# A change to a kernel

A Trainium2 kernel in raw Bass. Each change is traced through the code before it is run; then its result is given, and at the end why.

## The inputs

From the reference program:

~~~python
kernel_name = 'mk_adj_resnorm_d2_adj_r2_02f29c'
~~~

The reference program's inputs, by name, type and shape:

~~~text
x: float32 [4096, 256]
adj: float32 [4096, 4096]
L0_gnn_W: float32 [256, 256]
L0_gnn_b: float32 [256]
L1_gnn_ptr: int32 [33]
L1_gnn_Wq: float32 [256, 256]
L1_gnn_bq: float32 [256]
L1_gnn_Wk: float32 [256, 256]
L1_gnn_bk: float32 [256]
L1_gnn_Wv: float32 [256, 256]
L1_gnn_bv: float32 [256]
~~~

## The kernel

This version passes the check below. Parts that the changes do not touch are left out, as marked.

~~~python
import concourse.bass as bass
from concourse import mybir
from contextlib import ExitStack
def gnn_then_graph_attention(nc, x, adj, W0, b0, ptr, Wq, bq, Wk, bk, Wv, bv, out):
    F32, F32R, BF16, I32 = mybir.dt.float32, mybir.dt.float32r, mybir.dt.bfloat16, mybir.dt.int32
    ALU, ACT, AX = mybir.AluOpType, mybir.ActivationFunctionType, mybir.AxisListType
    P = 128
    N, F = x.shape
    NPTR = ptr.shape[0]
    GRAPH = 2048 // (NPTR - 1)
    KT = F // P
    RT = N // P
    ST = 8
    NS = RT // ST
    CW = 512
    NC = N // CW
# ... lines 17 to 38 left out
    def outside_count(s, n):
        return sum(has_outside(a, b) for a in range(NS) for b in range(NC) if (a, b) <= (s, n))
    ctx = ExitStack()
    with ctx:
# ... lines 43 to 51 left out
        degp = sb("degp", [P, RT, NS], F32)
# ... lines 53 to 96 left out
        b0b = adjb[:, 3, 6, 0:F]
        w0f = adjb[:, 3, 7, :].rearrange("p (k f) -> p k f", k=KT)
# ... lines 99 to 174 left out
        w0_loaded = sem("w0_loaded")
# ... lines 176 to 251 left out
        dense_deg_ready = sem("dense_deg_ready")
        small_deg_ready = sem("small_deg_ready")
        sums_done = sem("sums_done")
        d_res_pool = sem("d_res_pool")
        d_scaled = sem("d_scaled")
        xd_ps = sem("xd_ps")
        xd_hi_ready = sem("xd_hi_ready")
        xd_lo_ready = sem("xd_lo_ready")
        vd_ps = sem("vd_ps")
        vd_hi_ready = sem("vd_hi_ready")
        vd_lo_ready = sem("vd_lo_ready")
        vd_free = sem("vd_free")
        mout_step = sem("mout_step")
        mout_exp = sem("mout_exp")
        adjd_loaded = [sem(f"adjd_loaded{e}") for e in range(2)]
        sadj_loaded = sem("sadj_loaded")
        sadj_masked = sem("sadj_masked")
        t_ps = sem("t_ps")
        t_hi = sem("t_hi")
        t_lo = sem("t_lo")
        s_ps = sem("s_ps")
        scores = sem("scores")
        max_step = sem("max_step")
        probs = sem("probs")
        out_exp = sem("out_exp")
        z_step = sem("z_step")
        pt_ps = sem("pt_ps")
        pt_hi = sem("pt_hi")
        pt_lo = sem("pt_lo")
        pv_done = sem("pv_done")
        o_step = sem("o_step")
        res_d = sem("res_d")
        res_s = sem("res_s")
        bn_ready = sem("bn_ready")
        rstd_ready = sem("rstd_ready")
        normed = sem("normed")
        fin_free = sem("fin_free")
        stored = sem("stored")
        rs_ready = sem("rs_ready")
        rs_bn = sem("rs_bn")
        rs_rstd = sem("rs_rstd")
        xs_ready = sem("xs_ready")
        xs_kept = sem("xs_kept")
        xst_ps = sem("xst_ps")
        xst_hi_ready = sem("xst_hi_ready")
        xst_lo_ready = sem("xst_lo_ready")
        ts_ps = sem("ts_ps")
        ts_hi_ready = sem("ts_hi_ready")
        ts_lo_ready = sem("ts_lo_ready")
        vs_ps = sem("vs_ps")
        vs_hi_ready = sem("vs_hi_ready")
        vs_lo_ready = sem("vs_lo_ready")
        ss_ps = sem("ss_ps")
        sscores = sem("sscores")
        smax_step = sem("smax_step")
        sprobs = sem("sprobs")
        sout_exp = sem("sout_exp")
        sz_step = sem("sz_step")
        spt_ps = sem("spt_ps")
        spt_hi = sem("spt_hi")
        spt_lo = sem("spt_lo")
        spv_done = sem("spv_done")
        so_step = sem("so_step")
        block = ctx.enter_context(nc.Block())
        def hid_bank(g, q):
            return 4 + 2 * (g % 2) + q // 2, (q % 2) * F
        DG = DT // 4
        RSTD_GROUPS = ((0, 8), (8, 12), (12, 16))
        def dense_stat(e, name):
            at_, n = dict(z4=(0, 4), mx4=(4, 4), mx=(8, 1), m=(9, 1), bias=(10, 1), out=(11, 1), zs=(12, 1),
                          z=(13, 1), rz=(14, 1))[name]
            return tiny[:, 16 * e + at_:16 * e + at_ + n]
        def small_stat(name, u=None):
            at_ = 32 + 2 * ("mx", "t", "m", "bias", "dm", "out", "zs", "z", "rz").index(name)
            return tiny[:, at_:at_ + 2] if u is None else tiny[:, at_ + u:at_ + u + 1]
        rstd_d, shift_d = tiny[:, 50:66], tiny[:, 66:82]
        rstd_s, shift_s = tiny[:, 82:84], tiny[:, 84:86]
        rstd_r, shift_r = tiny[:, 86:90], tiny[:, 90:94]
        scratch = [[tiny[:, 94 + 24 * par + 8 * q:102 + 24 * par + 8 * q] for q in range(3)] for par in range(2)]
        mout, zout, cd, cs, lowest = rowc[:, 0:RT], rowc[:, RT:2 * RT], rowc[:, 64:80], rowc[:, 80:82], rowc[:, 96:96 + RT]
# ... lines 332 to 341 stand in the diff
                sp.dma_start(bq_in, bq.rearrange("(k p) -> p k", p=P)).then_inc(weights_loaded, 16)
                sp.dma_start(bk_in, bk.rearrange("(k p) -> p k", p=P)).then_inc(weights_loaded, 16)
                sp.dma_start(ptr_in, ptr[:, None]).then_inc(weights_loaded, 16)
            sp.dma_start(bvs[:], bv[None, :].to_broadcast((P, F))).then_inc(weights_loaded, 16)
            for s in range(NS):
                for n in range(NC):
                    k = NC * s + n
                    if k >= SLOTS:
                        before = divmod(k - SLOTS, NC)
                        sp.wait_ge(a_ready, k - SLOTS + 1)
                        if has_outside(*before):
                            sp.wait_ge(outside_done, outside_count(*before))
                    if k == SLOTS - 1:
                        sp.wait_ge(weights_split, 2)
                        sp.wait_ge(branch_ready, 1)
                    sp.dma_start(adjb[:, n % SLOTS], adj_chunks[BLOCKS[s], column_chunk(n)]).then_inc(slot_loaded[n % SLOTS], 16)
            sp.wait_ge(branch_ready, 1)
            flag = sp.value_load(irregular[0:1, 0:1], min_val=0, max_val=1)
            with sp.If(flag == 0):
                outside_all = outside_count(NS - 1, NC - 1)
                sp.wait_ge(outside_done, outside_all - 3)
                sp.dma_start(again, x_tiles[:, DT:RT, :]).then_inc(again_loaded, 16)
                sp.wait_ge(outside_done, outside_all - 2)
                sp.dma_start(xs_again[:], x_tiles[:, 0:DT, :]).then_inc(small_again_loaded, 16)
                sp.wait_ge(outside_done, outside_all)
                def load_dense(i, e):
                    sp.dma_start(adjd[:, e, :], adj_rows[i + DT, :, DT * P:N]).then_inc(adjd_loaded[e], 16)
                def load_small(m):
                    for u in range(2):
                        sp.dma_start(sadj[:, u, :], adj_blocks[2 * m + u, 2 * m + u]).then_inc(sadj_loaded, 16)
                def store(m):
                    sp.wait_ge(normed, 4 * m + 8)
                    sp.dma_start(out_pairs[m + PAIRS], fin[:, 0:2, :]).then_inc(stored, 16)
                    sp.dma_start(out_pairs[m], fin[:, 2:4, :]).then_inc(stored, 16)
                    sp.wait_ge(stored, 32 * m + 32)
                    sp.sem_inc(fin_free, 1)
                def body(m, first=False, last=False):
                    if not last:
                        sp.wait_ge(sadj_masked, m + 1)
                        load_small(m + 1)
                        for e in range(2):
                            sp.wait_ge(scores, 8 * m + 4 * e + 4)
                            load_dense(2 * m + 2 + e, e)
                    if not first:
                        store(m - 1)
                load_dense(0, 0)
                load_dense(1, 1)
                load_small(0)
                body(0, first=True)
                with sp.Fori(1, PAIRS - 1) as m:
                    body(m)
                body(PAIRS - 1, last=True)
                for rows, rows_of, count in ((out_pairs[PAIRS - 1], slice(2, 4), 4 * PAIRS + 2),
                                             (out_pairs[2 * PAIRS - 1], slice(0, 2), 4 * PAIRS + 4)):
                    sp.wait_ge(normed, count)
                    sp.dma_start(rows, fin[:, rows_of, :]).then_inc(stored, 16)
                sp.wait_ge(stored, 32 * PAIRS)
            with sp.Else():
                sp.wait_ge(mm_done, JT * NC * NS)
                sp.dma_start(xre[:], x_tiles).then_inc(xre_loaded, 16)
                sp.wait_ge(xn_ready, RT)
                sp.dma_start(wqf[:], Wq.rearrange("(k p) f -> p k f", p=P)).then_inc(g_loaded, 16)
                sp.dma_start(wkf[:], Wk.rearrange("(k p) f -> p k f", p=P)).then_inc(g_loaded, 16)
                sp.dma_start(wvf[:], Wv.rearrange("(k p) f -> p k f", p=P)).then_inc(g_loaded, 16)
                with nc.allow_non_contiguous_dma("two short columns"):
                    sp.dma_start(bqc[:], bq.rearrange("(k p) -> p k", p=P)).then_inc(g_loaded, 16)
                    sp.dma_start(bkc[:], bk.rearrange("(k p) -> p k", p=P)).then_inc(g_loaded, 16)
                sp.dma_start(gbv[:, 0:F], bv[None, :].to_broadcast((P, F))).then_inc(g_loaded, 16)
                sp.dma_start(ptri[0:NPTR, :], ptr[:, None]).then_inc(g_loaded, 16)
                with sp.Fori(0, RT) as i:
                    sp.wait_ge(g_max, i + 1)
                    sp.dma_start(adjr[:], adj_rows[i]).then_inc(g_adj, 16)
                    sp.wait_ge(g_fin, i + 2)
                    sp.dma_start(out_tiles[i], gfin[:]).then_inc(g_out, 16)
                    sp.wait_ge(g_out, 16 * i + 16)
                    sp.sem_inc(g_stored, 1)
        @block.gpsimd
        def _(pool):
            nc.gpsimd.memset(ident[:], 0.0).then_inc(ident_zeroed, 1)
            nc.gpsimd.memset(zerob[:], 0.0).then_inc(ident_zeroed, 1)
# ... lines 422 to 446 left out
            with pool.If(flag == 0):
# ... lines 448 to 489 left out
                pool.wait_ge(outside_done, outside_count(NS - 1, NC - 1))
# ... lines 491 to 523 left out
        def _(pe):
# ... lines 525 to 629 left out
            with pe.Fori(1, NS - 1) as s:
                row_block(s, clear_after(s))
            row_block(NS - 1, clear_after(NS - 1), last=True)
            pe.wait_ge(branch_ready, 1)
            flag = pe.value_load(irregular[0:1, 0:1], min_val=0, max_val=1)
            with pe.If(flag == 0):
# ... lines 636 to 765 left out
                for j in range(JT):
                    pe.wait_ge(at_ready[j], NC * NS)
                transpose_dense(0)
                transpose_dense(1)
                pe.wait_ge(acc_free, 4 * NS)
# ... lines 771 to 785 left out
            with pe.Else():
# ... lines 787 to 790 left out
                pe.wait_ge(acc_free, 4 * NS)
# ... lines 792 to 855 left out
        def _(act):
            act.wait_ge(w0_loaded, 32)
            nc.scalar.copy(w0_hi[:], w0f).then_inc(w0_split, 1)
# ... lines 859 to 878 left out
            def evacuate(s, n, j):
                k = NC * s + n
                act.wait_ge(t_done, JT * k + j + 1)
                if k >= 1:
                    act.wait_ge(mm_done, JT * (k - 1) + j + 1)
                nc.scalar.activation(at[:, j, :], ps[:, 4 + j, :].bitcast(BF16), ACT.Copy,
                                     accum_out=degp[:, JT * column_chunk(n) + j, s:s + 1]).then_inc(at_ready[j], 1)
# ... lines 886 to 908 left out
            for s in range(NS):
                for n in range(NC):
                    evacuate(s, n, 0)
                    outside(s, n, range(0, 3))
                    evacuate(s, n, 1)
                    if s >= 1 and n == 0:
                        evacuate(s, n, 2)
                        take_sums(s - 1)
                    outside(s, n, range(3, 6))
                    if not (s >= 1 and n == 0):
                        evacuate(s, n, 2)
# ... lines 920 to 922 left out
            with act.If(flag == 0):
# ... lines 924 to 929 left out
                def split_dense(g):
                    for k in range(KT):
                        act.wait_ge(xd_ps, 2 * g + k + 1)
                        nc.scalar.copy(xd_hi[:, k, g * CW:(g + 1) * CW], ps[:, 4 + 2 * (g % 2) + k, :]).then_inc(xd_hi_ready, 1)
                def value_dense(g):
                    for q in range(4):
                        t = 4 * g + q
                        act.wait_ge(vd_ps, t + 1)
                        nc.scalar.copy(vd[:, t, 0:F], ps[:, q, 0:F]).then_inc(vd_hi_ready, 1)
# ... lines 939 to 943 left out
                    last.then_inc(t_hi, 1)
                def pt_split(j, c):
                    act.wait_ge(pt_ps, 4 * j + c + 1)
                    nc.scalar.copy(ptd_hi[:, c % 2, :], ps[:, 4 + c % 2, :]).then_inc(pt_hi, 1)
                def exp_dense(i, e, c):
                    if c == 0:
                        act.wait_ge(max_step, 3 * i + 3)
                    cols = scd[:, e, c * CW:(c + 1) * CW]
                    nc.scalar.activation(cols, cols, ACT.Exp, bias=dense_stat(e, "bias"),
                                         accum_out=dense_stat(e, "z4")[:, c:c + 1]).then_inc(probs, 1)
                def exp_outside(i, e):
                    nc.scalar.activation(dense_stat(e, "out"), dense_stat(e, "m"), ACT.Exp, scale=-1.0,
                                         bias=mout[:, bass.ds(i + DT, 1)]).then_inc(out_exp, 1)
                def small_x(m):
                    act.wait_ge(rs_rstd, m + 1)
                    if not (isinstance(m, int) and m == 0):
                        act.wait_ge(xst_ps, m)
                    for u in range(2):
                        nc.scalar.activation(xs[:, u, :], rs[:, u, :], ACT.Identity, scale=rstd_s[:, u:u + 1],
                                             bias=shift_s[:, u:u + 1]).then_inc(xs_ready, 1)
                    for u in range(2):
                        nc.scalar.activation(y[:, 2 * m + u, :], rs[:, u, :], ACT.Identity, scale=rstd_s[:, u:u + 1],
                                             bias=shift_s[:, u:u + 1]).then_inc(xs_kept, 1)
                def small_pt_split(m):
                    act.wait_ge(spt_ps, m + 1)
                    nc.scalar.copy(pts_hi[:], ps[:, 1, 0:2 * P]).then_inc(spt_hi, 1)
                def small_split(m):
                    act.wait_ge(ts_ps, m + 1)
                    for f in range(KT):
                        last = nc.scalar.activation(ts_hi[:, f, :], ps[:, 1, f * 2 * P:(f + 1) * 2 * P], ACT.Identity,
                                                    bias=gv[:, f:f + 1])
                    last.then_inc(ts_hi_ready, 1)
                    for u in range(2):
                        act.wait_ge(vs_ps, 2 * m + u + 1)
                        nc.scalar.copy(vs_hi[:, u, :], ps[:, 2 + u, 0:F]).then_inc(vs_hi_ready, 1)
                def small_exp(m):
                    act.wait_ge(smax_step, 4 * m + 4)
                    for u in range(2):
                        nc.scalar.activation(sp_[:, u, :], sp_[:, u, :], ACT.Exp, scale=2.0, bias=small_stat("bias", u),
                                             accum_out=small_stat("zs", u)).then_inc(sprobs, 1)
                    nc.scalar.activation(small_stat("out"), small_stat("dm"), ACT.Exp).then_inc(sout_exp, 1)
                def normalise_results(m, results=range(4), count=1):
                    act.wait_ge(rstd_ready, m + count)
                    act.wait_ge(fin_free, m + 1)
                    for q in results:
                        nc.scalar.activation(fin[:, q, :], res[:, q, :], ACT.Identity, scale=rstd_r[:, q:q + 1],
                                             bias=shift_r[:, q:q + 1]).then_inc(normed, 1)
                def body(m, first=False, last=False):
                    if not first:
                        pt_split(2 * m - 1, 0)
                        pt_split(2 * m - 1, 1)
                        small_x(m)
                    act.wait_ge(xst_ps, m + 1)
                    nc.scalar.copy(xst_hi[:], ps[:, 0, :].rearrange("p (k w) -> p k w", k=KT)).then_inc(xst_hi_ready, 1)
                    exp_dense(2 * m, 0, 0)
                    exp_dense(2 * m, 0, 1)
                    if not first:
                        pt_split(2 * m - 1, 2)
                    exp_dense(2 * m, 0, 2)
                    exp_dense(2 * m, 0, 3)
                    exp_outside(2 * m, 0)
                    small_split(m)
                    if not first:
                        pt_split(2 * m - 1, 3)
                    pt_split(2 * m, 0)
                    pt_split(2 * m, 1)
                    if not first:
                        normalise_results(m - 1)
                    if not last:
                        split_t(m + 1)
                    exp_dense(2 * m + 1, 1, 0)
                    exp_dense(2 * m + 1, 1, 1)
                    pt_split(2 * m, 2)
                    exp_dense(2 * m + 1, 1, 2)
                    exp_dense(2 * m + 1, 1, 3)
                    pt_split(2 * m, 3)
                    small_exp(m)
                    exp_outside(2 * m + 1, 1)
                    small_pt_split(m)
                normalise_dense(1)
# ... lines 1024 to 1036 stand in the diff
                small_x(0)
                body(0, first=True)
                with act.Fori(1, PAIRS - 1) as m:
                    body(m)
                body(PAIRS - 1, last=True)
                for c in range(DC):
                    pt_split(2 * PAIRS - 1, c)
                normalise_results(PAIRS - 1, (2, 3))
                normalise_results(PAIRS - 1, (0, 1), count=2)
            with act.Else():
                take_sums(NS - 1)
                act.wait_ge(ln, 3)
                nc.scalar.activation(lnt[:, 3, :], lnt[:, 2, :], ACT.Sqrt).then_inc(std_ready, 1)
                act.wait_ge(g_wps, 1)
                for m in range(KT):
                    act.wait_ge(xn_ready, RT)
                    nc.scalar.mul(gmat[:, m, :], ps[:, m, 0:F], SCALE)
                    nc.scalar.copy(wvT[:, m, 0:F], ps[:, 2 + m, 0:F])
                nc.scalar.mul(gvec[:], ps[:, 4, 0:KT], SCALE)
                nc.scalar.mul(wvT[:, :, F], ps[:, 4, 2:2 + KT], SCALE)
                nc.scalar.mul(gbv[:, F:F + 1], ps[:, 4, 4:5], SCALE).then_inc(g_wsb, 1)
                for g in range(RT // 4):
                    for k in range(KT):
                        act.wait_ge(g_xt_ps, 2 * g + k + 1)
                        nc.scalar.copy(xT[:, k, g * CW:(g + 1) * CW], ps[:, k, :]).then_inc(g_xt, 1)
                with act.Fori(0, RT) as i:
                    act.wait_ge(g_t_ps, i + 1)
                    for m in range(KT):
                        last = nc.scalar.activation(tT[:, m, :], ps[:, 0, m * P:(m + 1) * P], ACT.Identity, bias=gvec[:, m:m + 1])
                    last.then_inc(g_t, 1)
                    act.wait_ge(g_max, i + 2)
                    nc.scalar.activation(sc[:], sc[:], ACT.Exp, bias=stat[:, 0:1], accum_out=stat[:, 1:2]).then_inc(g_exp, 1)
                    for c in range(NC):
                        act.wait_ge(g_pt_ps, NC * i + c + 1)
                        nc.scalar.copy(pT[:, JT * c:JT * (c + 1), :], ps[:, c, :].rearrange("p (t w) -> p t w", w=P)).then_inc(g_pt, 1)
                    act.wait_ge(g_var, i + 1)
                    nc.scalar.activation(stat[:, 5:6], stat[:, 4:5], ACT.Sqrt).then_inc(g_std, 1)
        @block.vector
        def _(dve):
            dve.wait_ge(w0_split, 1)
            nc.vector.tensor_tensor(w0_lo[:], w0f, w0_hi[:].bitcast(F32), ALU.subtract).then_inc(w0_split, 1)
            def xt_lo(g):
                for k in range(KT):
                    dve.wait_ge(xt_hi_ready, 2 * g + k + 1)
                    if g >= 2:
                        dve.wait_ge(hid_done, 4 * (g - 1))
                    nc.vector.tensor_tensor(xT_lo[:, g % 2, k, :], ps[:, 2 * (g % 2) + k, :],
                                            xT_hi[:, g % 2, k, :].bitcast(F32), ALU.subtract).then_inc(xt_lo_ready, 1)
            def weights_products_and_ptr():
                dve.wait_ge(weights_loaded, 16 * 7)
                dve.wait_ge(ones_ready, 2)
                nc.vector.tensor_tensor(bb_in, bq_in, bk_in, ALU.mult).then_inc(weights_products, 1)
                nc.vector.tensor_copy(ptr_f, ptr_in).then_inc(ptr_step, 1)
                nc.vector.tensor_copy(ptr_d, ptr_want).then_inc(ptr_step, 1)
                dve.wait_ge(ptr_step, 2)
                nc.vector.tensor_tensor(ptr_f, ptr_f, ptr_d, ALU.subtract).then_inc(ptr_step, 1)
                dve.wait_ge(ptr_step, 3)
                nc.vector.tensor_tensor(ptr_d, ptr_f, ptr_f, ALU.mult).then_inc(ptr_far, 1)
            xt_lo(0)
            for g in range(RT // 4):
                if g + 1 < RT // 4:
                    xt_lo(g + 1)
                if g == 4:
                    weights_products_and_ptr()
                for h in range(2):
                    bank, _ = hid_bank(g, 2 * h)
                    dve.wait_ge(hid_done, 4 * g + 2 * h + 2)
                    if g >= 1:
                        dve.wait_ge(hid_lo_ready, 2 * g + h - 1)
                    nc.vector.tensor_tensor(hsum[:, 2 * h:2 * h + 2, :], ps[:, bank, :].rearrange("p (t f) -> p t f", f=F),
                                            b0b[:, None, :].to_broadcast((P, 2, F)), ALU.add).then_inc(hsum_ready, 1)
                for h in range(2):
                    t = 4 * g + 2 * h
                    dve.wait_ge(hid_hi_ready, 2 * g + h + 1)
                    nc.vector.tensor_tensor(hid[:, t:t + 2, F:2 * F], hsum[:, 2 * h:2 * h + 2, :],
                                            hid[:, t:t + 2, 0:F].bitcast(F32), ALU.subtract).then_inc(hid_lo_ready, 1)
            def make_a(s, n):
                k = NC * s + n
                dve.wait_ge(slot_loaded[n % SLOTS], 16 * (k // SLOTS + 1))
                if k == 1:
# ... lines 1117 to 1129 left out
            def evacuate(s, n):
                k, j = NC * s + n, JT - 1
                dve.wait_ge(t_done, JT * k + j + 1)
                if k >= 1:
                    dve.wait_ge(mm_done, JT * (k - 1) + j + 1)
                nc.vector.tensor_scalar(at[:, j, :], ps[:, 4 + j, :].bitcast(BF16), 1.0, None, ALU.mult, ALU.add,
                                        accum_out=degp[:, JT * column_chunk(n) + j, s:s + 1]).then_inc(at_ready[j], 1)
# ... lines 1137 to 1153 left out
            for s in range(NS):
                for n in range(NC):
                    k = NC * s + n
                    if k >= 2:
                        evacuate(*divmod(k - 2, NC))
                        make_a(s, n)
                    if k == NC * (NS - 1) + DC + 2:
# ... lines 1161 to 1168 left out
            with dve.If(flag == 0):
# ... lines 1170 to 1188 left out
                def split_dense(g):
                    for k in range(KT):
                        dve.wait_ge(xd_hi_ready, 2 * g + k + 1)
                        cols = slice(g * CW, (g + 1) * CW)
                        tt(xd_lo[:, k, cols], ps[:, 4 + 2 * (g % 2) + k, :], xd_hi[:, k, cols].bitcast(F32),
                           ALU.subtract).then_inc(xd_lo_ready, 1)
                def value_dense(g):
                    for q in range(4):
                        t = 4 * g + q
                        dve.wait_ge(vd_hi_ready, t + 1)
                        tt(vd[:, t, F:2 * F], ps[:, q, 0:F], vd[:, t, 0:F].bitcast(F32), ALU.subtract)
                        tt(cd[:, t:t + 1], ps[:, q, F:F + 1], bqbk[:], ALU.add).then_inc(vd_free, 1)
# ... lines 1201 to 1264 left out
                    dve.wait_ge(ts_hi_ready, m + 1)
                    for f in range(KT):
                        last = stt(ts_lo[:, f, :], ps[:, 1, f * 2 * P:(f + 1) * 2 * P], gv[:, f:f + 1],
                                   ts_hi[:, f, :].bitcast(F32), ALU.add, ALU.subtract)
                    last.then_inc(ts_lo_ready, 1)
                def small_split_v(m):
                    for u in range(2):
                        dve.wait_ge(vs_hi_ready, 2 * m + u + 1)
                        tt(vs_lo[:, u, :], ps[:, 2 + u, 0:F], vs_hi[:, u, :].bitcast(F32), ALU.subtract)
                        tt(cs[:, u:u + 1], ps[:, 2 + u, F:F + 1], bqbk[:], ALU.add).then_inc(vs_lo_ready, 1)
                def small_scores(m):
                    dve.wait_ge(ss_ps, m + 1)
                    dve.wait_ge(sadj_masked, m + 1)
                    for u in range(2):
                        last = tt(sp_[:, u, :], ps[:, 0, u * 3 * P:u * 3 * P + P], sadjm[:, u, :], ALU.add)
                    last.then_inc(sscores, 1)
                    dve.wait_ge(sscores, m + 1)
                    dve.wait_ge(vs_lo_ready, 2 * m + 2)
                    nc.vector.reduce_max(small_stat("mx"), sp_[:], AX.X).then_inc(smax_step, 1)
                    dve.wait_ge(smax_step, 4 * m + 1)
                    mout_m = mout[:, bass.ds(2 * m, 2)]
                    stt(small_stat("t"), small_stat("mx"), 2.0, cs, ALU.mult, ALU.add).then_inc(smax_step, 1)
                    dve.wait_ge(smax_step, 4 * m + 2)
                    tt(small_stat("m"), small_stat("t"), mout_m, ALU.max).then_inc(smax_step, 1)
                    dve.wait_ge(smax_step, 4 * m + 3)
                    tt(small_stat("dm"), mout_m, small_stat("m"), ALU.subtract)
                    tt(small_stat("bias"), cs, small_stat("m"), ALU.subtract).then_inc(smax_step, 1)
                def small_split_pt(m):
                    dve.wait_ge(spt_hi, m + 1)
                    tt(pts_lo[:], ps[:, 1, 0:2 * P], pts_hi[:].bitcast(F32), ALU.subtract).then_inc(spt_lo, 1)
                def finish_small(m):
                    dve.wait_ge(sout_exp, m + 1)
                    tt(small_stat("z"), small_stat("out"), zout[:, bass.ds(2 * m, 2)], ALU.mult).then_inc(sz_step, 1)
                    dve.wait_ge(sz_step, 3 * m + 1)
                    tt(small_stat("z"), small_stat("z"), small_stat("zs"), ALU.add).then_inc(sz_step, 1)
                    dve.wait_ge(sz_step, 3 * m + 2)
                    nc.vector.reciprocal(small_stat("rz"), small_stat("z")).then_inc(sz_step, 1)
                    dve.wait_ge(spv_done, m + 1)
                    dve.wait_ge(normed, 4 * m + 4)
                    for u in range(2):
                        stt(res[:, 2 + u, :], bvs[:], small_stat("zs", u), ps[:, 7, u * F:(u + 1) * F], ALU.mult, ALU.add).then_inc(res_s, 1)
                    dve.wait_ge(sz_step, 3 * m + 3)
                    dve.wait_ge(xs_kept, 2 * m + 2)
                    for u in range(2):
                        dve.wait_ge(res_s, 2 * m + u + 1)
                        stt(res[:, 2 + u, :], res[:, 2 + u, :], small_stat("rz", u), y[:, 2 * m + u, :], ALU.mult, ALU.add).then_inc(so_step, 1)
                def body(m, first=False, last=False):
                    if not first:
                        split_pt(2 * m - 1, 0)
                        split_pt(2 * m - 1, 1)
                        make_scores(2 * m, 0, m, between=lambda: sums_dense(2 * m - 1, 1))
                        small_split_x(m)
                        finish_small(m - 1)
                        split_pt(2 * m - 1, 2)
                        small_split_t(m)
                        split_pt(2 * m - 1, 3)
                        small_split_v(m)
                        finish_dense(2 * m - 1, 1)
                        results_stats(m - 1)
                    else:
                        make_scores(2 * m, 0, m)
                        small_split_x(m)
                        small_split_t(m)
                        small_split_v(m)
                    split_pt(2 * m, 0)
                    make_scores(2 * m + 1, 1, m, between=lambda: split_pt(2 * m, 1))
                    if not last:
                        split_t(m + 1)
                    small_scores(m)
                    split_pt(2 * m, 2)
                    split_pt(2 * m, 3)
                    if not last:
                        small_residual(m + 1)
                    small_split_pt(m)
                    sums_dense(2 * m, 0)
                    finish_dense(2 * m, 0)
                dve.wait_ge(dense_deg_ready, 2)
                dve.wait_ge(again_loaded, 16)
                evacuate(NS - 1, NC - 2)
                dense_stats(0)
# ... lines 1345 to 1357 stand in the diff
                tt(least[:], least[:], lowest[:, :, None].to_broadcast((P, RT, NC)), ALU.subtract).then_inc(mout_step, 1)
                dve.wait_ge(acc_free, 4 * NS)
                for j in range(JT):
                    dve.wait_ge(at_ready[j], NC * NS)
                nc.vector.reduce_sum(deg[:, 0:DT], degp[:, 0:DT, :], AX.X).then_inc(small_deg_ready, 1)
# ... lines 1363 to 1378 stand in the diff
                dve.wait_ge(mout_step, 5)
                body(0, first=True)
                with dve.Fori(1, PAIRS - 1) as m:
                    body(m)
                body(PAIRS - 1, last=True)
                sums_dense(2 * PAIRS - 1, 1)
                split_pt(2 * PAIRS - 1, 0)
                split_pt(2 * PAIRS - 1, 1)
                finish_small(PAIRS - 1)
                split_pt(2 * PAIRS - 1, 2)
                results_stats(PAIRS - 1, (2, 3))
                split_pt(2 * PAIRS - 1, 3)
                finish_dense(2 * PAIRS - 1, 1)
                results_stats(PAIRS - 1, (0, 1))
            with dve.Else():
                evacuate(NS - 1, NC - 2)
                evacuate(NS - 1, NC - 1)
                for j in range(JT):
                    dve.wait_ge(at_ready[j], NC * NS)
                nc.vector.reduce_sum(deg[:], degp[:], AX.X).then_inc(deg_ready, 1)
                dve.wait_ge(deg_ready, 1)
                nc.vector.reciprocal(rdeg[:], deg[:]).then_inc(deg_ready, 1)
                dve.wait_ge(deg_ready, 2)
                dve.wait_ge(acc_free, 4 * NS)
                dve.wait_ge(xre_loaded, 16)
                with dve.Fori(0, RT) as t:
                    nc.vector.scalar_tensor_tensor(y[:, t, :], y[:, t, :], rdeg[:, bass.ds(t, 1)], xre[:, t, :],
                                                   ALU.mult, ALU.add).then_inc(y_raw, 1)
                    dve.wait_ge(y_raw, t + 1)
                    nc.vector.bn_stats(bst[:, t, :], y[:, t, :]).then_inc(y_stats, 1)
                dve.wait_ge(y_stats, RT)
                d, m2, var, sd, mean, rsd = (lnt[:, q, :] for q in range(6))
                nc.vector.tensor_tensor(d, bst[:, :, 1], bst[:, :, 4], ALU.subtract)
                nc.vector.tensor_tensor(m2, bst[:, :, 2], bst[:, :, 5], ALU.add)
                nc.vector.tensor_tensor(mean, bst[:, :, 1], bst[:, :, 4], ALU.add).then_inc(ln, 1)
                dve.wait_ge(ln, 1)
                nc.vector.tensor_scalar(m2, m2, 1.0 / F, EPS, ALU.mult, ALU.add)
                nc.vector.tensor_scalar(mean, mean, 0.5, None, ALU.mult)
                nc.vector.scalar_tensor_tensor(d, d, 0.25, d, ALU.mult, ALU.mult).then_inc(ln, 1)
                dve.wait_ge(ln, 2)
                nc.vector.tensor_tensor(var, d, m2, ALU.add).then_inc(ln, 1)
                dve.wait_ge(std_ready, 1)
                nc.vector.reciprocal(rsd, sd).then_inc(ln, 1)
                dve.wait_ge(ln, 4)
                nc.vector.tensor_tensor(rsd, rsd, var, ALU.mult).then_inc(ln, 1)
                dve.wait_ge(ln, 5)
                nc.vector.tensor_tensor(rsd, rsd, sd, ALU.add).then_inc(ln, 1)
                dve.wait_ge(ln, 6)
                nc.vector.tensor_scalar(rsd, rsd, 0.5, None, ALU.mult).then_inc(ln, 1)
                dve.wait_ge(ln, 7)
                nc.vector.reciprocal(rsd, rsd).then_inc(ln, 1)
                dve.wait_ge(ln, 8)
                with dve.Fori(0, RT) as t:
                    nc.vector.tensor_scalar(y[:, t, :], y[:, t, :], lnt[:, 4, bass.ds(t, 1)], lnt[:, 5, bass.ds(t, 1)],
                                            ALU.subtract, ALU.mult).then_inc(xn_ready, 1)
                dve.wait_ge(g_loaded, 16 * 7)
                dve.wait_ge(xn_ready, RT)
                nc.vector.tensor_tensor(bkc2[:], bqc[:], bkc[:], ALU.mult).then_inc(g_bb, 1)
                nc.vector.tensor_copy(ptrf[0:NPTR, :], ptri[0:NPTR, :]).then_inc(g_ptrf, 1)
                dve.wait_ge(g_ptrf, 1)
                dve.wait_ge(g_iota, 1)
                nc.vector.tensor_scalar(geq[0:NPTR, :], iota[0:NPTR, :], ptrf[0:NPTR, 0:1], None, ALU.is_ge).then_inc(g_geq, 1)
                dve.wait_ge(g_gid_ps, 1)
                nc.vector.tensor_copy(gid_col[:], ps[:, 5, 0:RT]).then_inc(g_gid, 1)
                for c in range(NC):
                    dve.wait_ge(g_gid_ps, c + 2)
                    nc.vector.tensor_copy(gid_row[:, c * CW:(c + 1) * CW], ps[:, 6, :]).then_inc(g_gid, 1)
                dve.wait_ge(g_wsb, 1)
                for t in range(RT):
                    dve.wait_ge(g_v_ps, t + 1)
                    nc.vector.tensor_tensor(v[:, t, :], ps[:, 2 + t % 2, 0:F + 1], gbv[:], ALU.add).then_inc(g_v, 1)
                dve.wait_ge(g_gid, NC + 1)
                dve.wait_ge(g_v, RT)
                nc.vector.tensor_copy(crow[:], v[:, :, F]).then_inc(g_chain, 1)
                dve.wait_ge(g_chain, 1)
                nc.vector.memset(stat[:], 0.0).then_inc(g_max, 1)
                nc.vector.memset(gfin[:], 0.0).then_inc(g_fin, 1)
                LINKS = 3 * NC + 8
                with dve.Fori(0, RT) as i:
                    links = [0]
# ... lines 1459 to 1490 left out
def kernel(x, adj, L0_gnn_W, L0_gnn_b, L1_gnn_ptr, L1_gnn_Wq, L1_gnn_bq, L1_gnn_Wk, L1_gnn_bk, L1_gnn_Wv, L1_gnn_bv):
# ... lines 1492 to 1496 left out
    for name, a in dict(x=x, adj=adj, W0=L0_gnn_W, b0=L0_gnn_b, ptr=L1_gnn_ptr, Wq=L1_gnn_Wq, bq=L1_gnn_bq,
# ... lines 1498 to 1505 left out
~~~

## The check

Each version is built for the chip and then run in the instruction-level simulator with its race detector on. The run must end, and the outputs must be finite and agree with the reference within bounds. A version can fail by a data race, a semaphore race, a deadlock, NaN or inf, wrong values, a read of memory that it has not written, or a refusal by the build. The simulator fills memory that was never written with NaN and refuses most reads of bytes that still belong to an earlier tile.

## Change 1, to the kernel above

~~~diff
--- before.py
+++ after.py
@@ -332,10 +332,11 @@
         x_parts = ((0, 1), (1, 2), (2, 4), (4, 6), (6, 8))
         @block.sync
         def _(sp):
-            sp.dma_start(w0f, W0.rearrange("(k p) f -> p k f", p=P)).then_inc(w0_loaded, 16)
-            sp.dma_start(b0b, b0[None, :].to_broadcast((P, F))).then_inc(w0_loaded, 16)
             for q, (a, z) in enumerate(x_parts):
                 sp.dma_start(y[:, 4 * a:4 * z, :], x_tiles[:, 4 * a:4 * z, :]).then_inc(x_loaded[q], 16)
+                if q == 0:
+                    sp.dma_start(w0f, W0.rearrange("(k p) f -> p k f", p=P)).then_inc(w0_loaded, 16)
+                    sp.dma_start(b0b, b0[None, :].to_broadcast((P, F))).then_inc(w0_loaded, 16)
             for w, dram in ((wq_in, Wq), (wk_in, Wk), (wv_in, Wv)):
                 sp.dma_start(w, dram.rearrange("(k p) f -> p k f", p=P)).then_inc(weights_loaded, 16)
             with nc.allow_non_contiguous_dma("short columns"):
@@ -1024,13 +1025,13 @@
                 take_sums(NS - 1)
                 split_dense(0)
                 split_dense(1)
+                value_dense(0)
+                split_dense(2)
                 normalise_dense(3)
+                value_dense(1)
+                split_dense(3)
                 act.wait_ge(mout_step, 3)
                 nc.scalar.activation(least[:], least[:], ACT.Exp, scale=2 * NEG).then_inc(mout_exp, 1)
-                value_dense(0)
-                split_dense(2)
-                value_dense(1)
-                split_dense(3)
                 value_dense(2)
                 split_t(0)
                 value_dense(3)
@@ -1345,13 +1346,17 @@
                 dense_stats(1)
                 dense_residual(2)
                 dense_stats(2)
+                evacuate(NS - 1, NC - 1)
                 normalise_dense(0)
-                evacuate(NS - 1, NC - 1)
                 dense_residual(3)
+                split_dense(0)
                 dense_stats(3)
-                split_dense(0)
                 normalise_dense(2)
                 split_dense(1)
+                value_dense(0)
+                split_dense(2)
+                value_dense(1)
+                split_dense(3)
                 nc.vector.tensor_reduce(lowest, least[:], AX.X, ALU.min).then_inc(mout_step, 1)
                 dve.wait_ge(mout_step, 1)
                 ts(mout, lowest, 2 * NEG, None, ALU.mult).then_inc(mout_step, 1)
@@ -1363,16 +1368,12 @@
                 dve.wait_ge(small_deg_ready, 1)
                 nc.vector.reciprocal(rdeg[:, 0:DT], deg[:, 0:DT]).then_inc(small_deg_ready, 1)
                 dve.wait_ge(small_deg_ready, 2)
-                value_dense(0)
-                split_dense(2)
                 small_residual(0, first=True)
-                value_dense(1)
-                split_dense(3)
+                value_dense(2)
                 dve.wait_ge(mout_exp, 1)
                 tt(zpart[:], zpart[:], least[:], ALU.mult).then_inc(mout_step, 1)
                 dve.wait_ge(mout_step, 4)
                 nc.vector.reduce_sum(zout, zpart[:], AX.X).then_inc(mout_step, 1)
-                value_dense(2)
                 split_t(0)
                 value_dense(3)
                 dve.wait_ge(vd_free, DT)
~~~

### Trace

1. The hunks, in order.
   - Sync queue: the `w0f` and `b0b` loads move behind the first `y` part. Touches `w0_loaded`, `x_loaded[0]` and `adjb[:, 3, 6:8]`.
   - ACT: `value_dense(0)` and `split_dense(2)` move ahead of `normalise_dense(3)`. `value_dense(1)` and `split_dense(3)` move ahead of the `mout_step` wait and the `least` exponential. Touches `ps` banks 0-3 and 4-7.
   - DVE, first part: `evacuate(NS - 1, NC - 1)` precedes `normalise_dense(0)`, and `split_dense(0)` precedes `dense_stats(3)`. Value and split groups 0-3 come before `lowest`.
   - DVE, second part: those calls leave their old places, and `value_dense(2)` precedes the `mout_exp` wait.

2. Sizes. `rowc` puts `cd` at 64 after `2 * RT`, which fits RT=32, hence N=4096, NS=4, NC=8. `RSTD_GROUPS` ends at 16, so DT=16, with four groups of four tiles. No buffer grows.

3. Hunk 1. Could the first consumer see a partial load? `act.wait_ge(w0_loaded, 32)` needs both 16s, and DVE reads `w0f` after `w0_split`. The Trainium skill's DMA page gives data as landed only at the full increment, and 32 is the full total of the two. `adjb` slot 3 is first reloaded at k=3 or later. If SLOTS is 4, that load stands behind `weights_split` and `branch_ready`. Each `x_loaded[q]` has its own count, so order is immaterial.

4. `evacuate(3, 7)`, k=31, on DVE. It waits `t_done` for `4*31+4 = 128` and `mm_done` for `4*30+4 = 124`. Both come from PE's row blocks before its `If`. It no longer stands behind `normalise_dense(0)`, so PE's `at_ready[j] >= NC * NS = 32` is met sooner. k=30 was evacuated earlier, so the order on `at_ready[3]` is kept.

5. `split_dense(0)` before `dense_stats(3)`. It waits `xd_hi_ready` 1 and 2, which ACT raises after `xd_ps` 1 and 2. PE's `transpose_dense(0)` needs group 0 normalised, which DVE has done, and all of `at_ready`. ACT first does `normalise_dense(1)`, whose rstd range is (0, 8). Tiles 0-7 are covered by `dense_stats(0)` and `(1)`, already issued. `take_sums(NS - 1)` follows and depends on the finished row blocks. No dependence on group 3 shows.

6. Does ACT now block before `normalise_dense(3)`? It needs `vd_ps` 1-4 and `xd_ps` 5-6. Group 2's normalisation is on DVE before `split_dense(1)`, with range (8, 12), so it needs no statistics of group 3. PE's remaining order is in the omitted lines 771-785. An order V0, T2, V1, T3, or T2 before V0, lets ACT through. An order placing T3 before V0, or a PE wait for all four normalisations before T2, would hold it. The printed lines show neither, so this remains the exposed point.

7. DVE then ACT, hand run.
   - DVE split1 follows ACT split1, and DVE value0 follows ACT value0 with `vd_hi_ready` 1-4.
   - DVE split2 needs `xd_hi_ready` 5-6 from ACT split2.
   - ACT then runs normalise 3 using `dense_stats(3)`, which DVE issued before normalise 2.
   - ACT value1 and split3 follow, with DVE value1 and split3 behind them.
   - Each waits on the other's preceding item, so there is no cycle between these two queues.

8. `mout_step`. DVE reaches 1, 2, 3 after `split_dense(3)`. ACT waits 3 after its own `split_dense(3)`, whose hi half DVE needed earlier. ACT then raises `mout_exp` before `value_dense(2)`. DVE `value_dense(2)` waits `vd_hi_ready` 9-12, then `mout_exp` 1. This runs forward, and increments 4 and 5 remain in order.

9. Banks. Does DVE's early `value_dense(0)` lose the protection of `acc_free, 4 * NS`? That wait now stands after it. PE still has `pe.wait_ge(acc_free, 4 * NS)` after its second transpose, before the omitted products. DVE reads banks 0-3 only after `vd_hi_ready`, so ordering passes through PE and ACT. Groups 2 and 3 reuse banks 4-7 after groups 0 and 1 have been split; the counts are monotone on each engine.

10. `bqbk` is read earlier by DVE, into `cd`. Its producer lies in omitted lines, as does any aliasing of `vd` or `least`. `small_residual(0)` still follows its `small_deg_ready` 2 wait, and `vd_free` still totals 16 in group order.

11. Nothing traced fails. The riskiest new dependence is ACT waiting for value 0 and transpose 2 before `normalise_dense(3)`. DVE's `normalise_dense(2)` ahead of `split_dense(1)` supplies what group 2 needs. The forecast is that it passes, with a stall on PE's unseen order as the leading danger.

Verdict before the run: it passes the check (chance of passing: 77 in 100).

### Result

The version passed the check.

## Why change 1 passed

A near version deadlocked:

~~~text
DeadlockException: Deadlock detected!
simulate(): machine quiescent with 58 timeline(s) still parked — deadlock:
  core 0 I-170: parked on SemWait { wait: SyncWait { sync_type: semaphore, id: 209, ant_name: Some("sadj_masked"), wait_mode: sem_ge_imm, wait_value: Some(1), wait_reg: None }, receive_overhead_ns: 0 }
  core 0 I-3454: parked on SemWait { wait: SyncWait { sync_type: semaphore, id: 199, ant_name: Some("xd_lo_ready"), wait_mode: sem_ge_imm, wait_value: Some(8), wait_reg: None }, receive_overhead_ns: 29 }
[cut]
~~~

From that version to this one:

~~~diff
--- before.py
+++ after.py
@@ -1030,7 +1030,7 @@
                 normalise_dense(3)
                 value_dense(1)
+                split_dense(3)
                 act.wait_ge(mout_step, 3)
                 nc.scalar.activation(least[:], least[:], ACT.Exp, scale=2 * NEG).then_inc(mout_exp, 1)
-                split_dense(3)
                 value_dense(2)
                 split_t(0)
~~~

The easiest place to break is the pair of `split_dense(3)` calls against `mout_step`. After the change DVE runs its `split_dense(3)` before the `lowest` reduce. Its first wait there is `dve.wait_ge(xd_hi_ready, 2 * g + k + 1)`, which is 7 for g=3, k=0. Only after that come the three `mout_step` increments: `lowest`, `mout` and the `least` subtract. ACT must therefore raise `xd_hi_ready` 7 and 8 before it stops at `act.wait_ge(mout_step, 3)`. The added ACT line `split_dense(3)`, placed ahead of that wait, does so.

The near version has that line after the wait. ACT would then wait for `mout_step` 3, DVE for `xd_hi_ready` 7, and neither could move. The message shows I-3454 parked on `xd_lo_ready` at 8, the last of DVE's 4 × 2 low halves. This fits DVE never finishing group 3. I-170, on `sadj_masked` at 1, is likely downstream. The ACT and DVE waits themselves are not among the printed entries.

In the kernel before the change, ACT also split group 3 after the exponential. It was safe because DVE's `split_dense(3)` then stood after the three increments. The rule comes from the code: a wait cannot precede, on its own in-order queue, the increment that its signaller needs.

On a chip. No chip run of this version is shown, and a pass in the simulator leaves that open.

The trace in hindsight. Step 8 decided it: ACT waits for 3 after its own `split_dense(3)`, whose high half DVE needs earlier. Step 7 had already set the same order for both queues. The near run breaks that order and deadlocks.

Step 1 is false in "Value and split groups 0-3 come before `lowest`". Splits 0-3 do, but of the value groups just 0 and 1 do; `value_dense(2)` and `value_dense(3)` come after.

Steps 6, 9 and 10 rested on left-out PE order, `bqbk` and aliasing lines, and step 5 partly on unseen normalisation code. The pass settles, for the simulator, that the PE order in step 6 admits the new ACT order and that no race was reported.

To carry over. When a split shared by two engines moves ahead of a semaphore chain on one engine, check that its other half also moves ahead of the wait on that chain.
